# A change to a kernel

A Trainium2 kernel in raw Bass. Each change is traced through the code before it is run; then its result is given, and at the end why.

## The inputs

From the reference program:

~~~python
kernel_name = 'mk_perceiver_d4_seqx_r8_5e0c7f'
~~~

The reference program's inputs, by name, type and shape:

~~~text
x: float32 [128, 32, 128]
ctx_2048: float32 [128, 257, 256]
mask_BxS2_if0: int32 [128, 257]
L0_xattn_W_in: float32 [128, 128]
L0_xattn_b_in: float32 [128]
L0_xattn_g_res: float32 [128]
L0_xattn_g_init: float32 [256]
L0_attn_Wq: float32 [128, 128]
L0_attn_Wk: float32 [128, 32]
L0_attn_Wv: float32 [128, 32]
L0_attn_Wo: float32 [128, 128]
L0_ffn_w_q: float32 [128, 2048]
L0_ffn_bn_gamma: float32 [2048]
L0_ffn_bn_beta: float32 [2048]
L0_ffn_keys: float32 [8, 32, 2, 128]
L0_ffn_down_embed: float32 [1024, 128]
L0_ffn_up_embed: float32 [1024, 128]
L1_xattn_w_qkv: float32 [384, 128]
L1_xattn_w_proj: float32 [128, 128]
L1_xattn_b_proj: float32 [128]
L1_attn_W_in: float32 [128, 512]
L1_attn_conv_w: float32 [256, 1, 4]
L1_attn_W_x: float32 [256, 32]
L1_attn_W_dt: float32 [16, 256]
L1_attn_b_dt: float32 [256]
L1_attn_W_Bp: float32 [16, 256]
L1_attn_D_param: float32 [256]
L1_attn_W_out: float32 [256, 128]
L1_ffn_W_fc: float32 [512, 128]
L1_ffn_ln_w: float32 [512]
L1_ffn_ln_b: float32 [512]
L1_ffn_W_proj: float32 [128, 512]
L2_xattn_Wq: float32 [128, 1024]
L2_xattn_Wkv: float32 [256, 2048]
L2_xattn_null_kv: float32 [2, 64]
L2_xattn_Wout: float32 [1024, 128]
L2_xattn_ln_scale: float32 [128]
L2_xattn_ln_bias: float32 [128]
L2_attn_Wq: float32 [128, 128]
L2_attn_bq: float32 [128]
L2_attn_Wk: float32 [128, 128]
L2_attn_bk: float32 [128]
L2_attn_Wv: float32 [128, 128]
L2_attn_bv: float32 [128]
L2_attn_temperature: float32 [16, 1, 1]
L2_ffn_w1: float32 [512, 128]
L2_ffn_b1: float32 [512]
L2_ffn_w2: float32 [128, 512]
L2_ffn_b2: float32 [128]
L3_xattn_W_in: float32 [128, 128]
L3_xattn_b_in: float32 [128]
L3_xattn_g_res: float32 [128]
L3_xattn_g_init: float32 [256]
L3_attn_Wf: float32 [128, 1, 1]
L3_attn_Wi: float32 [128, 1, 1]
L3_attn_Wh: float32 [128, 1, 1]
L3_ffn_W_lin: float32 [128, 128]
L3_ffn_b_lin: float32 [128]
L3_ffn_gate_w: float32 [8, 128]
L3_ffn_left: float32 [8, 128, 4]
L3_ffn_right: float32 [8, 4, 128]
~~~

## The kernel

This version passes the check below. Parts that the changes do not touch are left out, as marked.

~~~python
from contextlib import ExitStack
import concourse.bass as bass
import numpy as np
from concourse import mybir
F32 = mybir.dt.float32
BF16 = mybir.dt.bfloat16
I32 = mybir.dt.int32
U32 = mybir.dt.uint32
ALU = mybir.AluOpType
ACT = mybir.ActivationFunctionType
X = mybir.AxisListType.X
XY = mybir.AxisListType.XY
ds = bass.ds
B, SEQ, D = 128, 32, 128
CTX, CD = 257, 256
P = 128
BT = P // SEQ
TILES = B * SEQ // P
HEADS = 16
G = 4
# ... lines 21 to 41 left out
    scale = 1.0 / np.sqrt(hd)
# ... lines 43 to 46 left out
    lag = np.where((k >= j) & (k // SEQ == j // SEQ), k - j, 0)
# ... lines 48 to 52 left out
        self.nc, self.dram, self.sems = nc, dram, []
# ... lines 54 to 60 left out
        self.psum = ctx.enter_context(nc.psum_tensor("psum", [P, 8, 512], F32))
    def c(self, name):
        return self.const[:, CONST_AT[name]:CONST_AT[name] + CONST_WIDTHS[name]]
    def sem(self, name):
        handle = self.nc.alloc_semaphore(name=name)
        self.sems.append(handle)
        return handle
# ... lines 68 to 72 left out
    def __init__(self, core, stage, name, S, bank, transposed=True, rms=False, pack=1):
        nc = core.nc
        self.core, self.nc, self.S, self.bank, self.rms, self.pack = core, nc, S, bank, rms, pack
        sb = lambda n, w: stage.enter_context(nc.sbuf_tensor(f"{name}_front_{n}_sb", [P, S, w], F32))
# ... lines 77 to 79 left out
            self.xnT = sb("xnT", P)
        self.moments, self.rstd_done, self.normed, self.turned, self.xnT_done = (
            core.sem(f"{name}_front_{n}") for n in ("moments", "rstd_done", "normed", "turned", "xnT_done"))
    def streams(self, only):
        return range(self.S) if only is None else range(only, only + 1)
    def dve_moments(self, dve, n, only=None):
        dve.drain()
        for s in self.streams(only):
            self.nc.vector.bn_stats(self.stats[:, s, :], self.core.x[:, ds(n + s, 1), :])
        dve.drain()
        for s in self.streams(only):
            self.nc.vector.bn_aggr(self.mv[:, s, :], self.stats[:, s, :]).then_inc(self.moments, 1)
    def pool_rstd(self, pool, n, only=None):
        streams = self.streams(only)
        lo, hi, count = streams[0], streams[-1] + 1, len(streams)
        var = self.mv[:, lo:hi, 1:2]
        column = lambda k: self.var[:, lo:hi, k:k + 1]
        spread_s = lambda t: t[:, :].rearrange("p (s a) -> p s a", a=1).to_broadcast([P, count, 1])
        eps, half = spread_s(self.core.eps), spread_s(self.core.half)
        pool.wait_ge(self.moments, n + hi)
        self.nc.gpsimd.tensor_tensor(column(0), var, eps, ALU.add)
        if self.rms:
            pool.drain()
            self.nc.gpsimd.tensor_tensor(column(1), column(0), eps, ALU.mult)
            pool.drain()
            self.nc.gpsimd.tensor_tensor(column(0), column(1), var, ALU.add)
        pool.drain()
        self.nc.gpsimd.tensor_tensor(self.rstd[:, lo:hi, :], column(0), half, ALU.pow).then_inc(self.rstd_done, count)
    def dve_normalise(self, dve, n, only=None):
        for s in self.streams(only):
            dve.wait_ge(self.rstd_done, n + s + 1)
            self.nc.vector.tensor_scalar(self.xn[:, s, :], self.core.x[:, ds(n + s, 1), :], self.mv[:, s, 0:1],
                                         self.rstd[:, s, :], ALU.subtract, ALU.mult).then_inc(self.normed, 1)
    def pe_transpose(self, pe, n, only=None):
        for s in self.streams(only):
            pe.wait_ge(self.normed, n + s + 1)
            self.nc.tensor.transpose(self.bank(s)[:, 0:P], self.xn[:, s, :],
                                     self.core.c("ident")).then_inc(self.turned, 1)
    def act_copy(self, act, n, only=None):
# ... lines 119 to 123 left out
def load(eng, items, sem):
    for dst, src in items:
        eng.dma_start(dst, src).then_inc(sem, 16)
    return 16 * len(items)
def add_to_x(core, t, update):
    return core.nc.vector.tensor_tensor(core.x[:, ds(t, 1), :], core.x[:, ds(t, 1), :], update, ALU.add)
def over_steps(eng, steps, step):
    with eng.Fori(0, steps - 1) as it:
        step(it, True)
    step(steps - 1, False)
# ... lines 134 to 143 left out
    nc, dram = core.nc, core.dram
    LOADS = 4
    with ExitStack() as st:
        sb = lambda n, shape, dt=F32: st.enter_context(nc.sbuf_tensor(f"start_{n}", shape, dt))
# ... lines 148 to 161 left out
        halves = sb("halves", [P, TILES])
# ... lines 163 to 259 left out
def depool_cross(core, name):
    nc, dram = core.nc, core.dram
    S, PACK = 8, 4
    with ExitStack() as st:
        sb = lambda n, shape, dt=F32: st.enter_context(nc.sbuf_tensor(f"{name}_{n}", shape, dt))
# ... lines 265 to 271 left out
        front = Front(core, st, name, S, lambda s: core.psum[:, s // PACK, s % PACK * P:s % PACK * P + P], rms=True,
                      pack=PACK)
        out = lambda u: core.psum[:, 2 + u, :].rearrange("p (s d) -> p s d", d=D)
        w_in, w_done, copied, patch_done, x_b_done, out_done, added = (core.sem(f"{name}_{n}") for n in (
            "w_in", "w_done", "copied", "patch_done", "x_b_done", "out_done", "added"))
        block = st.enter_context(nc.Block())
        U = S // PACK
# ... lines 279 to 288 left out
            def step(it, more):
                for u in range(U):
                    pool.wait_ge(out_done, it * U + u + 1)
                    nc.gpsimd.tensor_tensor(patch[:, 4 * u:4 * u + 4, :], core.ctx_n[:, ds(it * S + 4 * u, PACK), :], g4,
                                            ALU.mult).then_inc(patch_done, 1)
                for u in range(U):
                    pool.wait_ge(added, it * U + u + 1)
                    nc.gpsimd.tensor_tensor(x_b[:, 4 * u:4 * u + 4, :], core.x[:, ds(it * S + 4 * u, PACK), :], b4,
                                            ALU.add).then_inc(x_b_done, 1)
                if more:
                    front.pool_rstd(pool, (it + 1) * S)
# ... lines 300 to 312 left out
            def step(it, more):
                if more:
                    front.dve_moments(dve, (it + 1) * S)
                    dve.wait_ge(front.turned, (it + 1) * S)
                    front.dve_normalise(dve, (it + 1) * S)
                for u in range(U):
                    dve.wait_ge(out_done, (it + 1) * U + u + 1)
                    x = core.x[:, ds(it * S + 4 * u, PACK), :]
                    dve.wait_ge(x_b_done, it * U + u + 1)
                    nc.vector.tensor_tensor(x, x_b[:, 4 * u:4 * u + 4, :], out(u), ALU.add).then_inc(added, 1)
# ... lines 323 to 347 left out
    nc, dram = core.nc, core.dram
    W = 4
    with ExitStack() as st:
        sb = lambda n, shape, dt=F32: st.enter_context(nc.sbuf_tensor(f"{name}_{n}", shape, dt))
# ... lines 352 to 366 left out
        front = Front(core, st, name, W, bank_a)
# ... lines 368 to 389 left out
            def step(t, j, live):
                if live(3):
                    normalise(t - 3, (j - 3) % W)
                if live(-1):
                    front.pool_rstd(pool, t + 1 - (j + 1) % W, only=(j + 1) % W)
                if live(1):
                    mask(t - 1, (j - 1) % W)
# ... lines 397 to 400 left out
            def turn_copy(t, s):
                act.wait_ge(turned, t + 1)
                nc.scalar.copy(probT[:, s, :, :], bank_a(s).rearrange("p (b w) -> p b w", b=BT)).then_inc(probT_done, 1)
# ... lines 404 to 413 left out
            def step(t, j, live):
                if live(0):
                    front.act_copy(act, t - j, only=j)
                if live(3):
                    turn_copy(t - 3, (j - 3) % W)
                if live(0):
                    v_copy(t, j)
                if live(3):
                    mix_copy(t - 3, (j - 3) % W)
                if live(2):
                    exp(t - 2, (j - 2) % W)
# ... lines 425 to 475 left out
            def project(t, s):
                pe.wait_ge(front.xnT_done, t + 1)
                for f in range(4):
                    nc.tensor.matmul(bank_b(s)[:, f * P:(f + 1) * P], w_qk[:, f, :], front.xnT[:, s, :], start=True, stop=True)
                for b in range(BT):
                    for g in range(G):
                        last = nc.tensor.matmul(bank_a(s)[32 * g:32 * g + 32, b * 32:(b + 1) * 32],
                                                front.xnT[:, s, b * 32:(b + 1) * 32], w_v[:, g, :], start=True, stop=True)
                last.then_inc(projected, 1)
# ... lines 485 to 490 left out
            def turn(t, s):
                pe.wait_ge(normal, t + 1)
                for b in range(BT):
                    last = nc.tensor.transpose(bank_a(s)[:, b * P:(b + 1) * P],
                                               prob[:, s, b * G:(b + 1) * G, :].rearrange("p g k -> p (g k)"), core.c("ident"))
                last.then_inc(turned, 1)
# ... lines 497 to 508 left out
            def step(t, j, live):
                if live(0):
                    if live(4):
                        pe.wait_ge(added, t - 3)
                    front.pe_transpose(pe, t - j, only=j)
                if live(3):
                    turn(t - 3, (j - 3) % W)
                if live(0):
                    project(t, j)
                if live(3):
                    mix(t - 3, (j - 3) % W)
                    out(t - 3, (j - 3) % W)
                if live(1):
                    score(t - 1, (j - 1) % W)
            pe.wait_ge(w_in, 16 * (2 + G))
            pipelined(pe, W, -1, 4, step)
def product_key_experts(core, name):
    nc, dram = core.nc, core.dram
    H, K, TOP, KG = 8, 32, 8, 16
    E = K * K
    with ExitStack() as outer:
        keep = lambda n, shape, dt=F32: outer.enter_context(nc.sbuf_tensor(f"{name}_{n}", shape, dt))
# ... lines 531 to 536 left out
        S, RING = 2, 4
        sb = keep
# ... lines 539 to 545 left out
        bias = sb("bias", [P, S, H])
# ... lines 547 to 558 left out
        front = Front(core, outer, f"{name}2", S, lambda s: core.psum[:, 7, 0:P])
# ... lines 560 to 635 left out
        def _(dve):
# ... lines 637 to 641 left out
            def tops(s, groups):
                for g in groups:
                    ins = nc.vector.max(top[:, s, g, :], sims[:, s, g, :])
# ... lines 645 to 760 left out
def query_keys(core, name, w_sim, b_sim, down, up, experts_in):
    nc, dram = core.nc, core.dram
    S, KG, K = 4, 16, 32
    TOKENS = B * SEQ
    with ExitStack() as st:
        sb = lambda n, shape, dt=F32: st.enter_context(nc.sbuf_tensor(f"{name}_keys_{n}", shape, dt))
# ... lines 767 to 780 left out
        halves = sb("halves", [P, KG])
        front = Front(core, st, f"{name}1", S, None, transposed=False)
# ... lines 783 to 803 left out
        def _(dve):
# ... lines 805 to 818 left out
            for k in range(4):
                ins = nc.vector.tensor_tensor(spread_w[:, k * 512:(k + 1) * 512], w_q[:, k * 512:(k + 1) * 512],
# ... lines 821 to 871 left out
def context_attention(core, name):
    nc, dram = core.nc, core.dram
    KEYS = CTX + SEQ
    scale = 8 ** -0.5
    with ExitStack() as outer:
        keep = lambda n, shape, dt=F32: outer.enter_context(nc.sbuf_tensor(f"{name}_{n}", shape, dt))
# ... lines 878 to 883 left out
        w_in, v_sent = core.sem(f"{name}_w_in"), core.sem(f"{name}_v_sent")
# ... lines 885 to 987 left out
        def _(act):
            def exps(t, b):
                for g in range(G):
                    act.wait_ge(maxed, (t * BT + b) * G + g + 1)
                    ins = nc.scalar.activation(prob[:, b % 2, g, :], scores(g), ACT.Exp, bias=nmax[:, b % 2, g:g + 1],
                                               accum_out=total[:, b % 2, g:g + 1])
                ins.then_inc(exped, 1)
            def tile(t, before, last):
                for b in range(BT):
# ... lines 997 to 1001 left out
                    nc.scalar.copy(endT[:, b % 2, :, :], turned_end).then_inc(end_copied, 1)
            act.wait_ge(zeroed, 1)
# ... lines 1004 to 1043 left out
        def _(pe):
            def score(t, b):
                pe.wait_ge(k_in[b], (t + 1) * 16)
                pe.wait_ge(prepared, t * BT + b + 1)
                for g in range(G):
                    rows = slice(32 * g, 32 * g + 32)
                    ins = nc.tensor.matmul(scores(g), q_bd[rows, b % 2, :, :].rearrange("p j w -> p (j w)"),
                                           k_all[rows, b, :], start=True, stop=True)
                ins.then_inc(scored, 1)
            def turn(t, b):
                n = t * BT + b
                turns = lambda k: [nc.tensor.transpose(turned_bank(k)[:, g, :], prob[:, b % 2, g, k * P:(k + 1) * P],
                                                       core.c("ident")) for g in range(G)][-1]
                pe.wait_ge(copied1, n + 1)
                turns(1).then_inc(turned1, 1)
                pe.wait_ge(copied0, n + 1)
                turns(0).then_inc(turned0, 1)
                pe.wait_ge(end_copied, n + 1)
                pe.wait_ge(ended, n + 1)
                for s in range(2):
                    ins = nc.tensor.transpose(turned_end[:, s, :],
                                              end[:, b % 2, 2 * s:2 * s + 2, :].rearrange("p g k -> p (g k)"), core.c("ident"))
                ins.then_inc(turned_tail, 1)
            def project(t):
                nc.tensor.matmul(OUT, attnT[:, :], w_proj[:, :], start=True, stop=False)
                nc.tensor.matmul(OUT, core.ones[0:1, :], b_proj[:, :], start=False, stop=True).then_inc(out_done, 1)
            def mix_values(t, b, before):
# ... lines 1071 to 1086 left out
                for g in range(G):
                    ins = nc.tensor.matmul(mix(g), v_end[:, g % 2, b, g // 2, :], endT[:, b % 2, g // 2, :],
                                           start=False, stop=True)
                ins.then_inc(mixed, 1)
# ... lines 1091 to 1100 left out
            pe.sem_inc(scored, BT)
            pe.sem_inc(spread_out, 2)
            pe.sem_inc(mixed, 2)
            for done in (copied0, copied1, end_copied):
                pe.sem_inc(done, 1)
# ... lines 1106 to 1111 left out
def own_qkv(core, name, qT, kT, v, v_rows, v_sent, scale, w_in, w_proj, b_proj):
    nc, dram = core.nc, core.dram
    S, U = 8, 2
    with ExitStack() as st:
        w = st.enter_context(nc.sbuf_tensor(f"{name}_w", [D, 3 * D], F32))
        front = Front(core, st, name, S, lambda s: core.psum[:, s // 4, s % 4 * P:s % 4 * P + P], pack=4)
        made, q_done, kv_done = (core.sem(f"{name}_own_{n}") for n in ("made", "q_done", "kv_done"))
# ... lines 1119 to 1133 left out
        def _(act):
            with act.Fori(0, TILES // S) as it:
                front.act_copy(act, it * S)
                for u in range(U):
                    act.wait_ge(made, it * U + u + 1)
                    nc.scalar.activation(qT[:, ds(it * S + 4 * u, 4), :], tiles(core.psum[:, 2 + u, :]), ACT.Copy,
                                         scale=scale).then_inc(q_done, 1)
# ... lines 1141 to 1149 left out
        @block.tensor
        def _(pe):
            pe.wait_ge(w_in, 48)
            pe.sem_inc(q_done, U)
            with pe.Fori(0, TILES // S) as it:
                front.pe_transpose(pe, it * S)
                for u in range(U):
                    xnT = front.xnT[:, 4 * u:4 * u + 4, :].rearrange("p s w -> p (s w)")
                    pe.wait_ge(front.xnT_done, it * S + 4 * u + 4)
                    pe.wait_ge(q_done, it * U + u + 1)
                    nc.tensor.matmul(core.psum[:, 2 + u, :], w[:, 0:D], xnT, start=True, stop=True)
                    nc.tensor.matmul(core.psum[:, 4 + u, :], w[:, D:2 * D], xnT, start=True, stop=True)
                    for s in range(4):
                        last = nc.tensor.matmul(core.psum[:, 6 + u, s * P:(s + 1) * P], front.xnT[:, 4 * u + s, :],
                                                w[:, 2 * D:3 * D], start=True, stop=True)
# ... lines 1165 to 1343 stand in the diff
    C = H // P
    with ExitStack() as st:
        sb = lambda n, shape, dt=F32: st.enter_context(nc.sbuf_tensor(f"{name}_{n}", shape, dt))
        w_fc = sb("w_fc", [D, H])
        w_proj = sb("w_proj", [P, C, D])
        ln_w = sb("ln_w", [P, C])
        ln_b = sb("ln_b", [P, C])
        row = sb("row", [1, D])
        mass = sb("mass", [P, 2])
        limit = sb("limit", [P, 2, 2])
        low = sb("low", [P, H])
        h = sb("h", [P, S, H])
        hT = sb("hT", [P, S, C, P])
        h_stats, h_mv = sb("h_stats", [P, S, 6]), sb("h_mv", [P, S, 2])
        h_var, h_rstd = sb("h_var", [P, S, 1]), sb("h_rstd", [P, S, 1])
        bank_a = lambda s: core.psum[:, 2 * s, :]
        bank_b = lambda s: core.psum[:, 2 * s + 1, :]
        front = Front(core, st, name, S, bank_a)
        (w_in, masses, summed, w_done, row_made, row_done, wide, gelued, h_moments, h_rstd_done, h_normed, turned,
         hT_done, out_done, added) = (core.sem(f"{name}_{n}") for n in (
# ... lines 1364 to 1371 left out
        def _(pool):
            def step(it, more):
                n = it * S
                for s in range(S):
                    pool.wait_ge(h_moments, n + s + 1)
                    nc.gpsimd.tensor_tensor(h_var[:, s, :], h_mv[:, s, 1:2], core.eps[:, :], ALU.add)
                pool.drain()
                for s in range(S):
                    nc.gpsimd.tensor_tensor(h_rstd[:, s, :], h_var[:, s, :], core.half[:, :],
                                            ALU.pow).then_inc(h_rstd_done, 1)
                if more:
                    front.pool_rstd(pool, n + S)
# ... lines 1384 to 1386 left out
        def _(act):
            act.wait_ge(row_made, 1)
            nc.scalar.copy(row[:, :], core.psum[0:1, 6, 0:D]).then_inc(row_done, 1)
            with act.Fori(0, TILES // S) as it:
# ... lines 1391 to 1395 left out
                for s in range(S):
                    act.wait_ge(turned, n + s + 1)
                    nc.scalar.copy(hT[:, s, :, :], bank_a(s).rearrange("p (c w) -> p c w", c=C)).then_inc(hT_done, 1)
        @block.vector
        def _(dve):
# ... lines 1401 to 1420 left out
            def step(it, more):
                n = it * S
                for s in range(S):
                    dve.wait_ge(gelued, n + s + 1)
                    nc.vector.bn_stats(h_stats[:, s, :], h[:, s, :])
                dve.drain()
                for s in range(S):
                    nc.vector.bn_aggr(h_mv[:, s, :], h_stats[:, s, :]).then_inc(h_moments, 1)
                for s in range(S):
                    dve.wait_ge(h_rstd_done, n + s + 1)
                    nc.vector.tensor_scalar(h[:, s, :], h[:, s, :], h_mv[:, s, 0:1], h_rstd[:, s, :], ALU.subtract,
                                            ALU.mult).then_inc(h_normed, 1)
                if more:
                    front.dve_moments(dve, n + S)
                    front.dve_normalise(dve, n + S)
                for s in range(S):
                    dve.wait_ge(out_done, n + s + 1)
                    add_to_x(core, n + s, bank_b(s)[:, 0:D]).then_inc(added, 1)
# ... lines 1439 to 1442 left out
        def _(pe):
# ... lines 1444 to 1451 left out
            pe.sem_inc(added, S)
            pe.wait_ge(row_done, 1)
            with pe.Fori(0, TILES // S) as it:
                n = it * S
                front.pe_transpose(pe, n)
                for s in range(S):
                    pe.wait_ge(added, n + s + 1)
                    pe.wait_ge(front.xnT_done, n + s + 1)
                    nc.tensor.matmul(bank_b(s), front.xnT[:, s, :], w_fc[:, :], start=True, stop=True).then_inc(wide, 1)
                for s in range(S):
# ... lines 1462 to 1465 left out
                    last.then_inc(turned, 1)
# ... lines 1467 to 1472 left out
def wide_context_attention(core, name):
    with ExitStack() as outer:
        keep = lambda n, shape, dt=F32: outer.enter_context(core.nc.sbuf_tensor(f"{name}_{n}", shape, dt))
# ... lines 1476 to 1479 left out
        xnT = keep("xnT", [D, TILES, P])
# ... lines 1481 to 1485 left out
def fold_weights(core, name, m_h, u_h, w_null, v_null, last_rows):
    nc, dram = core.nc, core.dram
    F = 64
    with ExitStack() as st:
        sb = lambda n, shape, dt=F32: st.enter_context(nc.sbuf_tensor(f"{name}_{n}", shape, dt))
# ... lines 1491 to 1494 left out
        rows = sb("rows", [B, HEADS, D])
        rows_made, rows_done, rows_out = (core.sem(f"{name}_{n}") for n in ("rows_made", "rows_done", "rows_out"))
        qk_in, vo_in, diag_done, m_made, m_out, u_made, u_out, null_made = (core.sem(f"{name}_{n}") for n in (
# ... lines 1498 to 1569 left out
def transposed_tokens(core, name, xnT, w_null, null_tok):
    nc = core.nc
    S, U = 8, 2
    with ExitStack() as st:
        front = Front(core, st, name, S, lambda s: core.psum[:, s // 4, s % 4 * P:s % 4 * P + P], transposed=False, pack=4)
# ... lines 1575 to 1606 left out
def wide_attention(core, name, st, m_h, u_h, v_null, last_rows, xnT, null_tok):
    nc, dram = core.nc, core.dram
# ... lines 1609 to 1612 left out
    sb = lambda n, shape, dt=F32: st.enter_context(nc.sbuf_tensor(f"{name}_{n}", shape, dt))
# ... lines 1614 to 1636 left out
     lastT_done, mixed, mix_out, tail_in, out_done, z_copied, z_done, z_used) = (core.sem(f"{name}_{n}") for n in (
         "ln_in", "zeroed", "q_made", "q_out", "null_first", "null_rest", "scored", "maxed", "exped",
         "scaled", "turned", "probT_done", "lastT_done", "mixed", "mix_out", "tail_in", "out_done", "z_copied",
         "z_done", "z_used"))
# ... lines 1641 to 1722 left out
    def _(act):
        def exps(t, u):
            s = u % 2
            act.wait_ge(maxed, t * UNITS + u + 1)
            for g in range(2):
                ins = nc.scalar.activation(prob[:, s, g, :], scores(s)[:, g, :], ACT.Exp,
                                           bias=nmax[:, s, g:g + 1], accum_out=total[:, s, g:g + 1])
# ... lines 1730 to 1879 left out
def folded_attention(core, name):
    nc, dram = core.nc, core.dram
    S = 4
    CH = S * BT
    with ExitStack() as st:
        sb = lambda n, shape, dt=F32: st.enter_context(nc.sbuf_tensor(f"{name}_{n}", shape, dt))
# ... lines 1886 to 1889 left out
        bias = sb("bias", [P, 3 * D])
# ... lines 1891 to 1893 left out
        rows = sb("rows", [P, 2, 3, CH, SEQ])
# ... lines 1895 to 1905 left out
        front = Front(core, st, name, S, bank_a)
# ... lines 1907 to 1935 left out
                def step(it, more):
                    if more:
                        front.dve_moments(dve, (it + 1) * S)
                        dve.wait_ge(front.turned, (it + 1) * S)
                        front.dve_normalise(dve, (it + 1) * S)
                    for s in range(S):
                        dve.wait_ge(projected, it * S + s + 1)
                        nc.vector.tensor_tensor(qkv[:, ds(it * S + s, 1), :, :].rearrange("p t f d -> p (t f d)"),
                                                bank_b(s)[:, 0:3 * D], bias[:, :], ALU.add).then_inc(qkv_done, 1)
# ... lines 1945 to 2069 left out
def quantised_ffn(core, name):
    nc, dram = core.nc, core.dram
    S, H = 4, 512
    C = H // P
    ROUND = 1.5 * 2.0 ** 23
    with ExitStack() as st:
        sb = lambda n, shape, dt=F32: st.enter_context(nc.sbuf_tensor(f"{name}_{n}", shape, dt))
# ... lines 2077 to 2093 left out
        scale = sb("scale", [P, 2])
# ... lines 2095 to 2098 left out
        front = Front(core, st, name, S, bank_a, transposed=False)
# ... lines 2100 to 2120 left out
        def _(act):
            with act.Fori(0, TILES // S) as it:
# ... lines 2123 to 2126 left out
                for s in range(S):
                    act.wait_ge(wide, n + s + 1)
                    nc.scalar.activation(h[:, ds(n + s, 1), :], bank_b(s), ACT.Gelu,
                                         scale=scale[:, 0:1]).then_inc(gelued, 1)
# ... lines 2131 to 2256 left out
def min_gru(core, name):
    nc, dram = core.nc, core.dram
    S, U = 8, 2
    N = S // U * P
    with ExitStack() as st:
        sb = lambda n, shape, dt=F32: st.enter_context(nc.sbuf_tensor(f"{name}_{n}", shape, dt))
        w = sb("w", [D, 3])
        neg = sb("neg", [D, 3])
        soft = sb("soft", [P, U, 2, N])
# ... lines 2266 to 2272 left out
        bank = lambda s: core.psum[:, s // 4, s % 4 * P:s % 4 * P + P]
        front = Front(core, st, name, S, bank, pack=4)
        unit = lambda u: front.xnT[:, u * 4:u * 4 + 4, :].rearrange("p s w -> p (s w)")
        (w_in, signed, softs, diffs, gates, states, out_done) = (core.sem(f"{name}_{n}") for n in (
            "w_in", "signed", "softs", "diffs", "gates", "states", "out_done"))
# ... lines 2278 to 2307 left out
        def _(dve):
            dve.wait_ge(w_in, 16)
            nc.vector.tensor_scalar(neg[:, :], w[:, :], -1.0, None, ALU.mult)
            def step(it, more):
# ... lines 2312 to 2356 left out
def lora_experts(core, name):
    nc, dram = core.nc, core.dram
    S, E, R = 4, 8, 4
    with ExitStack() as st:
        sb = lambda n, shape, dt=F32: st.enter_context(nc.sbuf_tensor(f"{name}_{n}", shape, dt))
# ... lines 2362 to 2365 left out
        gate = sb("gate", [P, S, E])
# ... lines 2367 to 2375 left out
        front = Front(core, st, name, S, bank_a)
        (w_in, gated, shifted, exped, weighted, turned, narrowT_done, out_done) = (core.sem(f"{name}_{n}") for n in (
# ... lines 2378 to 2388 left out
        def _(act):
            with act.Fori(0, TILES // S) as it:
# ... lines 2391 to 2396 left out
                for s in range(S):
                    act.wait_ge(turned, n + s + 1)
                    nc.scalar.copy(narrowT[:, s, :], bank_a(s)[0:E * R, 0:P]).then_inc(narrowT_done, 1)
        @block.vector
        def _(dve):
            def step(it, more):
# ... lines 2403 to 2448 left out
        def _(pe):
            pe.wait_ge(w_in, 64)
            with pe.Fori(0, TILES // S) as it:
                n = it * S
                front.pe_transpose(pe, n)
                for s in range(S):
                    pe.wait_ge(front.xnT_done, n + s + 1)
                    nc.tensor.matmul(bank_a(s)[:, P:P + E + E * R], front.xnT[:, s, :], w_gate[:, :], start=True,
                                     stop=True).then_inc(gated, 1)
                for s in range(S):
                    pe.wait_ge(weighted, n + s + 1)
                    nc.tensor.transpose(bank_a(s)[0:E * R, 0:P],
                                        narrow[:, s, :, :].rearrange("p e r -> p (e r)"),
                                        core.c("ident")).then_inc(turned, 1)
# ... lines 2463 to 2468 left out
def finish(core):
    nc = core.nc
    stored = core.sem("stored")
# ... lines 2472 to 2478 left out
        core = Core(nc, dram, ctx)
# ... lines 2480 to 2499 left out
def layouts(v):
# ... lines 2501 to 2513 left out
    a["L0_ffn_w_q"] = v["L0_ffn_w_q"]
    a["L0_ffn_w_q_T"] = v["L0_ffn_w_q"].T.reshape(16, P, D).transpose(1, 0, 2)
    a["L0_ffn_keys"] = v["L0_ffn_keys"].transpose(3, 2, 0, 1).reshape(P, 16, 32)
    a["L0_ffn_gamma"] = v["L0_ffn_bn_gamma"].reshape(16, P).T
    a["L0_ffn_beta"] = v["L0_ffn_bn_beta"].reshape(16, P).T
    a["L0_ffn_down_T"] = v["L0_ffn_down_embed"].T
    a["L0_ffn_up"] = v["L0_ffn_up_embed"].reshape(8, P, D).transpose(1, 0, 2)
    a["ctx_T"] = v["ctx_2048"].transpose(0, 2, 1)
    qk_rows, v_by_half = np.split(v["L1_xattn_w_qkv"], [2 * D])
    a["L1_xattn_w_qkv_T"] = np.concatenate([qk_rows, v_by_half.reshape(2, 2, 32, D).transpose(1, 0, 2, 3).reshape(D, D)]).T
    a["L1_xattn_w_proj_T"] = v["L1_xattn_w_proj"].T
    a["L1_xattn_b_proj"] = v["L1_xattn_b_proj"].reshape(1, D)
    halves = lambda t: t.reshape(2, P, -1).transpose(1, 0, 2)
    a["L1_attn_W_in"] = v["L1_attn_W_in"].reshape(D, 4, P)
    a["L1_attn_W_x"] = halves(v["L1_attn_W_x"])
# ... lines 2529 to 2535 stand in the diff
    a["L1_ffn_W_proj_T"] = v["L1_ffn_W_proj"].T.reshape(4, P, D).transpose(1, 0, 2)
    a["L1_ffn_ln_w"] = v["L1_ffn_ln_w"].reshape(4, P).T
    a["L1_ffn_ln_b"] = v["L1_ffn_ln_b"].reshape(4, P).T
    F = 64
    heads = lambda w: w.reshape(-1, HEADS, F).transpose(2, 1, 0)
    a["L2_xattn_WqT"] = heads(v["L2_xattn_Wq"])
    a["L2_xattn_WkT"] = heads(v["L2_xattn_Wkv"][:, 0:HEADS * F])
    a["L2_xattn_WvT"] = heads(v["L2_xattn_Wkv"][:, HEADS * F:])
    a["L2_xattn_Wo"] = v["L2_xattn_Wout"].reshape(HEADS, F, D).transpose(1, 0, 2)
    a["L2_xattn_null_kv_T"] = v["L2_xattn_null_kv"].T
    a["L2_xattn_ln_scale"] = v["L2_xattn_ln_scale"].reshape(1, D)
    a["L2_xattn_ln_bias"] = v["L2_xattn_ln_bias"].reshape(1, D)
    a["L2_xattn_ctx_last_T"] = v["ctx_2048"][:, CTX - 1, :].T.reshape(2, P, B).transpose(1, 0, 2)
    a["L2_attn_Wqkv"] = np.concatenate([v[f"L2_attn_W{f}"] for f in "qkv"], axis=1)
# ... lines 2550 to 2567 left out
    dram = {k: nc.dram_tensor(f"{k}_dram", a.shape, mybir.dt.from_np(a.dtype), kind="ExternalInput").ap()
            for k, a in arrays.items()}
# ... lines 2570 to 2573 left out
~~~

## The check

Each version is built for the chip and then run in the instruction-level simulator with its race detector on. The run must end, and the outputs must be finite and agree with the reference within bounds. A version can fail by a data race, a semaphore race, a deadlock, NaN or inf, wrong values, a read of memory that it has not written, or a refusal by the build. The simulator fills memory that was never written with NaN and refuses most reads of bytes that still belong to an earlier tile.

## Change 1, to the kernel above

~~~diff
--- before.py
+++ after.py
@@ -1165,179 +1165,212 @@
                     last.then_inc(made, 1)
 def gated_scan(core, name):
     nc, dram = core.nc, core.dram
-    V, W, C, N = 2, 4, 2, 512
-    S = V * W
-    R = 16
+    W, C, N, R = 4, 2, 512, 16
+    STEPS = TILES // W
+    TAPS = 4
+    TOP = 1.0
     with ExitStack() as st:
         sb = lambda n, shape, dt=F32: st.enter_context(nc.sbuf_tensor(f"{name}_{n}", shape, dt))
         w_in = sb("w_in", [D, 2 * C, P])
-        w_x = sb("w_x", [P, C, 2 * R])
-        w_dt = sb("w_dt", [2 * R, C, P])
-        w_bp = sb("w_bp", [2 * R, C, P])
+        taps = sb("taps", [D, TAPS, C, P])
+        w_u = sb("w_u", [D, TAPS, C, P])
+        w_x = sb("w_x", [P, C, G, 2 * R])
+        w_low = sb("w_low", [P, P])
         w_out = sb("w_out", [P, C, D])
-        taps = sb("taps", [P, C, 4])
         b_dt = sb("b_dt", [P, C])
+        below = sb("below", [P, C])
         skip = sb("skip", [P, C])
-        conv = sb("conv", [P, V, C, N])
-        u = sb("u", [P, V, C, N])
-        z = sb("z", [P, V, C, N])
-        low = sb("low", [2 * R, V, N])
-        soft = sb("soft", [P, V, C, N])
-        dt = sb("dt", [P, V, C, N])
-        ub = sb("ub", [P, V, C, N])
-        y = sb("y", [P, V, C, N])
-        bank = lambda v, k: core.psum[:, 4 * v + k, :]
-        in_bank = (1, 2, 3, 0)
-        b_bank = (3, 0)
-        front = Front(core, st, name, S, lambda s: bank(s // W, 0)[:, s % W * P:(s % W + 1) * P], transposed=False)
-        xnT = sb("xnT", [D, V, N])
-        (wts_in, zeroed, in_done, conv_first, conv_done, u_done, low_made, low_done, dt_made, b_made, soft_done, y_done,
-         out_done) = (core.sem(f"{name}_{n}") for n in (
-             "wts_in", "zeroed", "in_done", "conv_first", "conv_done", "u_done", "low_made", "low_done", "dt_made",
-             "b_made", "soft_done", "y_done", "out_done"))
-        z_made, z_out, dt_read, added = (core.sem(f"{name}_{n}") for n in ("z_made", "z_out", "dt_read", "added"))
+        u = sb("u", [P, 3, C, N])
+        z = sb("z", [P, 3, C, N])
+        low = sb("low", [P, 2, N])
+        soft = sb("soft", [P, 2, C, N])
+        ub = sb("ub", [P, C, N])
+        y = sb("y", [P, 2, C, N])
+        xnT = sb("xnT", [D, 2, N])
+        x_bank, low_bank = core.psum[:, 0, :], core.psum[:, 1, :]
+        u_bank, z_bank, dt_bank = (lambda c, k=k: core.psum[:, k + c, :] for k in (2, 4, 6))
+        front = Front(core, st, name, W, lambda s: x_bank[:, s * P:(s + 1) * P], transposed=False)
+        (cleared, wts_in, scaled, u_made, u_done, z_made, z_done, low_made, low_done, dt_made, b_made, soft_in, soft_done,
+         ub_done, y_done, out_done, added) = (core.sem(f"{name}_{n}") for n in (
+             "cleared", "wts_in", "scaled", "u_made", "u_done", "z_made", "z_done", "low_made", "low_done", "dt_made",
+             "b_made", "soft_in", "soft_done", "ub_done", "y_done", "out_done", "added"))
         block = st.enter_context(nc.Block())
         seqs = lambda t: t.rearrange("p (b t) -> p b t", t=SEQ)
-        STEPS = TILES // S
+        within = lambda t: 0 <= t < STEPS
         @block.sync
         def _(sp):
-            sp.wait_ge(zeroed, 1)
-            load(sp, [(w_in[:, :, :], dram[f"{name}_W_in"]), (w_x[:, :, :], dram[f"{name}_W_x"]),
-                      (w_dt[0:R, :, :], dram[f"{name}_W_dt"]), (w_bp[R:2 * R, :, :], dram[f"{name}_W_Bp"]),
-                      (w_out[:, :, :], dram[f"{name}_W_out"]), (taps[:, :, :], dram[f"{name}_conv_w"]),
+            load(sp, [(w_in[:, :, :], dram[f"{name}_W_in"]),
+                      (taps[:, :, :, :].rearrange("p a c w -> p (a c w)"), dram[f"{name}_taps"].to_broadcast([D, TAPS * C * P])),
+                      (w_out[:, :, :], dram[f"{name}_W_out"]),
                       (b_dt[:, :], dram[f"{name}_b_dt"]), (skip[:, :], dram[f"{name}_D_param"])], wts_in)
+            load(sp, [(w_x[:, :, g, :], dram[f"{name}_W_x"]) for g in range(G)], wts_in)
+            sp.wait_ge(cleared, 1)
+            for c in range(C):
+                load(sp, [(w_low[32 * c:32 * c + R, :], dram[f"{name}_W_dt"][:, c, :]),
+                          (w_low[64 + 32 * c + R:96 + 32 * c, :], dram[f"{name}_W_Bp"][:, c, :])], wts_in)
+        WEIGHTS = 16 * (5 + G + 2 * C)
         @block.gpsimd
         def _(pool):
-            nc.gpsimd.memset(w_dt[:, :, :], 0.0)
-            nc.gpsimd.memset(w_bp[:, :, :], 0.0).then_inc(zeroed, 1)
-            with pool.Fori(0, STEPS) as it:
-                front.pool_rstd(pool, it * S)
+            nc.gpsimd.memset(w_low[:, :], 0.0).then_inc(cleared, 1)
+            front.pool_rstd(pool, 0)
+            pool.wait_ge(wts_in, WEIGHTS)
+            for a in range(TAPS):
+                nc.gpsimd.tensor_tensor(w_u[:, a, :, :], w_in[:, 0:C, :], taps[:, a, :, :], ALU.mult)
+            nc.gpsimd.tensor_scalar(below[:, :], b_dt[:, :], -1.0, TOP, ALU.mult, ALU.add).then_inc(scaled, 1)
+            for t in range(1, STEPS):
+                front.pool_rstd(pool, t * W)
         @block.scalar
         def _(act):
-            act.wait_ge(wts_in, 128)
-            with act.Fori(0, STEPS) as it:
-                for v in range(V):
-                    act.wait_ge(front.turned, it * S + (v + 1) * W)
-                    nc.scalar.copy(xnT[:, v, :], bank(v, 0)).then_inc(front.xnT_done, 1)
-                n = it * V * C
-                for v in range(V):
-                    for c in range(C):
-                        act.wait_ge(in_done, n + v * C + c + 1)
-                        nc.scalar.activation(conv[:, v, c, :], bank(v, 1 + c), ACT.Copy,
-                                             scale=taps[:, c, 3:4]).then_inc(conv_first, 1)
-                for v in range(V):
-                    act.wait_ge(z_made, it * V + v + 1)
-                    for c in range(C):
-                        ins = nc.scalar.activation(z[:, v, c, :], bank(v, in_bank[C + c]), ACT.Silu)
-                    ins.then_inc(z_out, 1)
-                for v in range(V):
-                    for c in range(C):
-                        act.wait_ge(conv_done, n + v * C + c + 1)
-                        nc.scalar.activation(u[:, v, c, :], conv[:, v, c, :], ACT.Silu).then_inc(u_done, 1)
-                for v in range(V):
-                    act.wait_ge(low_made, it * V + v + 1)
-                    nc.scalar.copy(low[:, v, :], bank(v, 0)[0:2 * R, :]).then_inc(low_done, 1)
-                for v in range(V):
-                    for c in range(C):
-                        act.wait_ge(dt_read, n + v * C + c + 1)
-                        nc.scalar.activation(soft[:, v, c, :], bank(v, 1 + c), ACT.Abs, bias=b_dt[:, c:c + 1])
+            def turn_copy(t):
+                act.wait_ge(front.turned, (t + 1) * W)
+                nc.scalar.copy(xnT[:, t % 2, :], x_bank).then_inc(front.xnT_done, 1)
+            def low_copy(t):
+                act.wait_ge(low_made, t + 1)
+                nc.scalar.copy(low[:, t % 2, :], low_bank).then_inc(low_done, 1)
+            def shortfall(t):
+                if t >= 2:
+                    act.wait_ge(y_done, t - 1)
+                for c in range(C):
+                    act.wait_ge(dt_made, t * C + c + 1)
+                    nc.scalar.activation(soft[:, t % 2, c, :], dt_bank(c), ACT.Relu, scale=-1.0,
+                                         bias=below[:, c:c + 1]).then_inc(soft_in, 1)
+            def softplus(t):
+                both = soft[:, t % 2, :, :]
                 act.drain()
-                for v in range(V):
-                    nc.scalar.activation(soft[:, v, :, :], soft[:, v, :, :], ACT.Exp, scale=-1.0)
+                nc.scalar.activation(both, both, ACT.Exp, scale=-1.0, bias=TOP)
                 act.drain()
-                for v in range(V):
-                    nc.scalar.activation(soft[:, v, :, :], soft[:, v, :, :], ACT.Ln, bias=1.0).then_inc(soft_done, 1)
+                nc.scalar.activation(both, both, ACT.Ln, bias=1.0).then_inc(soft_done, 1)
+            def gates(t):
+                if t >= 3:
+                    act.wait_ge(y_done, t - 2)
+                for c in range(C):
+                    act.wait_ge(u_made, t * C + c + 1)
+                    nc.scalar.activation(u[:, t % 3, c, :], u_bank(c), ACT.Silu).then_inc(u_done, 1)
+                for c in range(C):
+                    act.wait_ge(z_made, t * C + c + 1)
+                    nc.scalar.activation(z[:, t % 3, c, :], z_bank(c), ACT.Silu).then_inc(z_done, 1)
+            act.wait_ge(scaled, 1)
+            for t in range(-1, STEPS + 2):
+                if within(t - 2):
+                    shortfall(t - 2)
+                if within(t - 1):
+                    low_copy(t - 1)
+                if within(t + 1):
+                    turn_copy(t + 1)
+                if within(t - 2):
+                    softplus(t - 2)
+                if within(t):
+                    gates(t)
         @block.vector
         def _(dve):
-            dve.wait_ge(wts_in, 128)
-            def step(it, more):
-                n = it * V * C
-                for v in range(V):
-                    for tap in range(3):
-                        lag = 3 - tap
-                        for c in range(C):
-                            if tap == 0:
-                                dve.wait_ge(conv_first, n + v * C + c + 1)
-                            nc.vector.scalar_tensor_tensor(
-                                seqs(conv[:, v, c, :])[:, :, lag:], seqs(bank(v, 1 + c))[:, :, 0:SEQ - lag],
-                                taps[:, c, tap:tap + 1], seqs(conv[:, v, c, :])[:, :, lag:], ALU.mult, ALU.add)
-                        dve.drain()
-                    dve.sem_inc(conv_done, C)
-                for v in range(V):
-                    for c in range(C):
-                        dve.wait_ge(dt_made, n + v * C + c + 1)
-                        nc.vector.tensor_scalar(dt[:, v, c, :], bank(v, 1 + c), b_dt[:, c:c + 1], 0.0,
-                                                ALU.add, ALU.max).then_inc(dt_read, 1)
-                    for c in range(C):
-                        dve.wait_ge(b_made, n + v * C + c + 1)
-                        nc.vector.tensor_tensor(ub[:, v, c, :], u[:, v, c, :], bank(v, b_bank[c]), ALU.mult)
-                    dve.drain()
-                if more:
-                    front.dve_moments(dve, (it + 1) * S)
-                    front.dve_normalise(dve, (it + 1) * S)
-                for v in range(V):
-                    dve.wait_ge(soft_done, it * V + v + 1)
-                    nc.vector.tensor_tensor(dt[:, v, :, :], dt[:, v, :, :], soft[:, v, :, :], ALU.add)
-                    dve.drain()
-                    nc.vector.tensor_scalar(dt[:, v, :, :], dt[:, v, :, :], 1e-4, 1.0, ALU.max, ALU.min)
-                    dve.drain()
-                    nc.vector.tensor_scalar(dt[:, v, :, :], dt[:, v, :, :], -1.0, 1.0, ALU.mult, ALU.add)
-                    dve.drain()
-                    nc.vector.memset(dt[:, v, :, :].rearrange("p c (b t) -> p (c b) t", t=SEQ)[:, :, 0:1], 0.0)
-                    dve.drain()
-                    for c in range(C):
-                        nc.vector.tensor_tensor_scan(y[:, v, c, :], dt[:, v, c, :], ub[:, v, c, :], 0.0, ALU.mult, ALU.add)
-                    dve.drain()
-                    for c in range(C):
-                        nc.vector.scalar_tensor_tensor(y[:, v, c, :], u[:, v, c, :], skip[:, c:c + 1], y[:, v, c, :],
-                                                       ALU.mult, ALU.add)
-                    dve.drain()
-                    nc.vector.tensor_tensor(y[:, v, :, :], y[:, v, :, :], z[:, v, :, :], ALU.mult).then_inc(y_done, 1)
-                for v in range(V):
-                    dve.wait_ge(out_done, it * V + v + 1)
-                    x = core.x[:, ds(it * S + v * W, W), :]
-                    nc.vector.tensor_tensor(x, x, bank(v, 3).rearrange("p (t w) -> p t w", w=D),
-                                            ALU.add).then_inc(added, 1)
+            def driven(t):
+                for c in range(C):
+                    dve.wait_ge(b_made, t * C + c + 1)
+                    ins = nc.vector.tensor_tensor(ub[:, c, :], u[:, t % 3, c, :], u_bank(c), ALU.mult)
+                    ins.then_inc(ub_done, 1)
+            def scan(t):
+                a, out = soft[:, t % 2, :, :], y[:, t % 2, :, :]
+                dve.wait_ge(soft_done, t + 1)
+                nc.vector.tensor_scalar(a, a, 1e-4, 1.0, ALU.max, ALU.min)
+                dve.drain()
+                nc.vector.tensor_scalar(a, a, -1.0, 1.0, ALU.mult, ALU.add)
+                dve.drain()
+                nc.vector.memset(a.rearrange("p c (b t) -> p (c b) t", t=SEQ)[:, :, 0:1], 0.0)
+                dve.drain()
+                for c in range(C):
+                    nc.vector.tensor_tensor_scan(out[:, c, :], a[:, c, :], ub[:, c, :], 0.0, ALU.mult, ALU.add)
+                dve.drain()
+                for c in range(C):
+                    nc.vector.scalar_tensor_tensor(out[:, c, :], u[:, t % 3, c, :], skip[:, c:c + 1], out[:, c, :],
+                                                   ALU.mult, ALU.add)
+                dve.drain()
+                dve.wait_ge(z_done, (t + 1) * C)
+                nc.vector.tensor_tensor(out, out, z[:, t % 3, :, :], ALU.mult).then_inc(y_done, 1)
+            def add(t):
+                dve.wait_ge(out_done, t + 1)
+                x = core.x[:, t * W:(t + 1) * W, :]
+                nc.vector.tensor_tensor(x, x, x_bank.rearrange("p (t w) -> p t w", w=D), ALU.add).then_inc(added, 1)
             front.dve_moments(dve, 0)
             front.dve_normalise(dve, 0)
-            over_steps(dve, STEPS, step)
+            dve.wait_ge(wts_in, WEIGHTS)
+            for t in range(-1, STEPS + 4):
+                if within(t - 4):
+                    add(t - 4)
+                if within(t - 2):
+                    driven(t - 2)
+                if within(t + 2):
+                    front.dve_moments(dve, (t + 2) * W)
+                    dve.wait_ge(front.turned, (t + 2) * W)
+                    front.dve_normalise(dve, (t + 2) * W)
+                if within(t - 2):
+                    scan(t - 2)
         @block.tensor
         def _(pe):
-            pe.wait_ge(wts_in, 128)
-            pe.sem_inc(added, V)
-            with pe.Fori(0, STEPS) as it:
-                n = it * V * C
-                front.pe_transpose(pe, it * S)
-                for v in range(V):
-                    pe.wait_ge(added, it * V + v + 1)
-                    pe.wait_ge(front.xnT_done, it * V + v + 1)
-                    for m in range(2 * C):
-                        ins = nc.tensor.matmul(bank(v, in_bank[m]), w_in[:, m, :], xnT[:, v, :], start=True, stop=True)
-                        if m < C:
-                            ins.then_inc(in_done, 1)
-                    ins.then_inc(z_made, 1)
-                for v in range(V):
-                    pe.wait_ge(z_out, it * V + v + 1)
-                    pe.wait_ge(u_done, n + v * C + C)
+            def reduce(t):
+                pe.wait_ge(u_done, (t + 1) * C)
+                for c in range(C):
+                    last = nc.tensor.matmul(low_bank, w_x[:, c, :, :].rearrange("p g r -> p (g r)"), u[:, t % 3, c, :],
+                                            start=(c == 0), stop=(c == C - 1))
+                last.then_inc(low_made, 1)
+            def turn(t):
+                if t >= 1:
+                    pe.wait_ge(front.xnT_done, t)
+                if t >= 5:
+                    pe.wait_ge(added, t - 4)
+                front.pe_transpose(pe, t * W)
+            def convolve(t):
+                pe.wait_ge(front.xnT_done, t + 1)
+                if t >= 2:
+                    pe.wait_ge(ub_done, (t - 1) * C)
+                for c in range(C):
+                    for lag in range(TAPS):
+                        last = nc.tensor.matmul(seqs(u_bank(c))[:, :, lag:], w_u[:, TAPS - 1 - lag, c, :],
+                                                seqs(xnT[:, t % 2, :])[:, :, 0:SEQ - lag], start=(lag == 0),
+                                                stop=(lag == TAPS - 1))
+                    last.then_inc(u_made, 1)
+            def gate(t):
+                for c in range(C):
+                    nc.tensor.matmul(z_bank(c), w_in[:, C + c, :], xnT[:, t % 2, :], start=True, stop=True).then_inc(z_made, 1)
+            def widen(t):
+                pe.wait_ge(low_done, t + 1)
+                if t >= 1:
+                    pe.wait_ge(soft_in, t * C)
+                if t + 1 < STEPS:
+                    pe.wait_ge(u_done, (t + 2) * C)
+                for c in range(C):
+                    rows = slice(32 * c, 32 * c + 32)
+                    nc.tensor.matmul(dt_bank(c), w_low[rows, :], low[rows, t % 2, :], start=True, stop=True).then_inc(dt_made, 1)
+                for c in range(C):
+                    rows = slice(64 + 32 * c, 96 + 32 * c)
+                    nc.tensor.matmul(u_bank(c), w_low[rows, :], low[rows, t % 2, :], start=True, stop=True).then_inc(b_made, 1)
+            def project(t):
+                pe.wait_ge(y_done, t + 1)
+                if t >= 1:
+                    pe.wait_ge(added, t)
+                for k in range(W):
                     for c in range(C):
-                        last = nc.tensor.matmul(bank(v, 0)[0:2 * R, :], w_x[:, c, :], u[:, v, c, :], start=(c == 0),
-                                                stop=(c == C - 1))
-                    last.then_inc(low_made, 1)
-                for v in range(V):
-                    pe.wait_ge(low_done, it * V + v + 1)
-                    for c in range(C):
-                        nc.tensor.matmul(bank(v, 1 + c), w_dt[:, c, :], low[:, v, :], start=True,
-                                         stop=True).then_inc(dt_made, 1)
-                    for c in range(C):
-                        nc.tensor.matmul(bank(v, b_bank[c]), w_bp[:, c, :], low[:, v, :], start=True,
-                                         stop=True).then_inc(b_made, 1)
-                for v in range(V):
-                    pe.wait_ge(y_done, it * V + v + 1)
-                    for t in range(W):
-                        for c in range(C):
-                            last = nc.tensor.matmul(bank(v, 3)[:, t * P:(t + 1) * P], y[:, v, c, t * P:(t + 1) * P],
-                                                    w_out[:, c, :], start=(c == 0), stop=(c == C - 1))
-                    last.then_inc(out_done, 1)
+                        last = nc.tensor.matmul(x_bank[:, k * P:(k + 1) * P], y[:, t % 2, c, k * P:(k + 1) * P],
+                                                w_out[:, c, :], start=(c == 0), stop=(c == C - 1))
+                last.then_inc(out_done, 1)
+            pe.wait_ge(wts_in, WEIGHTS)
+            pe.wait_ge(scaled, 1)
+            for t in range(-1, STEPS + 3):
+                if within(t - 1):
+                    reduce(t - 1)
+                if within(t + 1):
+                    turn(t + 1)
+                if within(t):
+                    convolve(t)
+                if within(t - 3):
+                    if t + 1 < STEPS:
+                        pe.wait_ge(front.xnT_done, t + 2)
+                    project(t - 3)
+                if within(t):
+                    if t >= 1:
+                        pe.wait_ge(z_done, t * C)
+                    gate(t)
+                if within(t - 1):
+                    widen(t - 1)
 def ternary_ffn(core, name):
     nc, dram = core.nc, core.dram
     S, H = 4, 512
@@ -2529,7 +2562,7 @@
     a["L1_attn_W_dt"] = v["L1_attn_W_dt"].reshape(16, 2, P)
     a["L1_attn_W_Bp"] = v["L1_attn_W_Bp"].reshape(16, 2, P)
     a["L1_attn_W_out"] = halves(v["L1_attn_W_out"])
-    a["L1_attn_conv_w"] = halves(v["L1_attn_conv_w"].reshape(2 * P, 4))
+    a["L1_attn_taps"] = v["L1_attn_conv_w"].reshape(2 * P, 4).T.reshape(1, 4 * 2 * P)
     a["L1_attn_b_dt"] = v["L1_attn_b_dt"].reshape(2, P).T
     a["L1_attn_D_param"] = v["L1_attn_D_param"].reshape(2, P).T
     a["L1_ffn_W_fc_T"] = v["L1_ffn_W_fc"].T
~~~

### Trace

1. Hunks in order.
 - Constants: `W, C, N, R = 4, 2, 512, 16`, `STEPS = TILES // W`; B=128, SEQ=32 and P=128 give TILES=32, so STEPS=8.
 - Buffers: new `w_u`, `w_low`, `below`; `u`, `z` with 3 slots; `low`, `soft`, `y`, `xnT` with 2; `ub` with 1.
 - PSUM: x bank 0, low 1, u 2-3, z 4-5, dt 6-7.
 - Sync: 5 + 4 + 4 loads on `wts_in`. Pool: memset, folded tap weights, `below`, rstd for each tile.
 - ACT, DVE, PE: unrolled software pipelines replace the `Fori` loops.
 - Layout: `L1_attn_taps`, [1, 1024], replaces `conv_w`.

2. Weights. `WEIGHTS = 16 * (5 + G + 2 * C)` = 16*13 = 208, which equals the 13 loads, and every waiter asks for the full total. `w_low` is cleared before its loads by `sp.wait_ge(cleared, 1)`. For c=1 the loads fill rows 32-47 and 112-127; the remaining rows are zero from the memset. The tap array is (tap, c, p), as `w_u[:, a, :, :]` expects, and lag uses tap `TAPS - 1 - lag`, as the removed code did. Matmul rows start at 0, 32, 64 and 96, which the Trainium skill's tensor engine page lists as legal start partitions.

3. Arithmetic. `below` = 1 - b_dt; Relu of (below - raw) followed by exp(1 - s) is exp(min(1, raw + b_dt)), and Ln with bias 1 gives the softplus of that. Softplus(1) is about 1.31, above the clamp at 1.0, so capping changes nothing after `ALU.min`. The values agree.

4. Bank 0. At PE index L the order is turn(L+1), then project(L-3). turn(5), at L=4, follows project(0) at L=3 and waits `added` >= 1. project(1), at L=4, waits `front.xnT_done` >= 6, so tile 5 has been copied out, and `added` >= 1. At L=7 there is no new turn. At L=10, project(7) waits `added` >= 7. Bank 0 is ordered throughout.

5. `xnT`, `low`, bank 1. turn_copy(3) overwrites slot 1, read by convolve(1) and gate(1) at L=1; it waits for turn(3) at L=2, and matmuls complete in program order. reduce(t) at L=t+1 follows widen(t-1), which waited `low_done` >= t. low_copy(t) waits for reduce(t), later on PE than widen(t-2). All three close.

6. SBUF rings. shortfall(t) waits `y_done` >= t-1, so scan(t-2) has left its `soft` slot. gates(t) waits `y_done` >= t-2, so scan(t-3) has left its `u` and `z` slots. scan(t) writes `y[t % 2]` after add(t-2) waited `out_done` >= t-1. `ub` has one slot, but scan drains after reading it and driven runs on the same engine. `xn` is protected by `dve.wait_ge(front.turned, (t + 2) * W)`. Banks 4-5 are protected by `pe.wait_ge(z_done, t * C)`, banks 6-7 by `pe.wait_ge(soft_in, t * C)`.

7. Can the pipelines block? Middle trip, index 4: PE turn(5) needs normed tile 5 (DVE index 3) and `added` 1 (DVE index 4, fed by project(0) at PE index 3). convolve(4) needs `ub_done` 6, from driven(2) at DVE index 4, fed by widen(2) at PE index 3. project(1) needs scan(1) at DVE index 3, whose `soft_done` comes from ACT index 3. widen(3) needs gates(4) for u, fed by convolve(4) earlier in that PE trip. ACT index 4 needs `dt_made` from PE index 3, then reduce(3) and turn(5), both before the PE's waits on its results. No cycle appears.

8. Banks 2-3, middle trip. They carry conv results of convolve(t), read by ACT gates(t), then B products of widen(t-1), read by DVE driven(t-1). At L=4: convolve(4) waits `ub_done` >= 6, so driven(2) is finished; widen(3) then waits `u_done` >= 10, so gates(4) has read. The guard against overwriting the previous B product is thus in convolve, `pe.wait_ge(ub_done, (t - 1) * C)`, not in widen. The question is what guards the trip without a convolve.

9. Banks 2-3, last trips.
 - L=7: convolve(7) waits `ub_done` >= 12, covering driven(0) to driven(5). widen(6) waits `u_done` >= 16 and writes the B product of tile 6 to banks 2-3.
 - L=8: reduce(7) waits `u_done` >= 16. There is no turn(9), convolve(8) or gate(8).
 - L=8, project(5): waits `y_done` >= 6 and `added` >= 5.
 - L=8, widen(7): waits `low_done` >= 8 and `soft_in` >= 14; `if t + 1 < STEPS` is false. It then writes banks 6-7 and banks 2-3.
 No wait here names `ub_done` >= 14, the completion of driven(6).

10. Could another wait imply driven(6)? DVE index 8 runs add(4), then driven(6), then scan(6).
 - `added` 5 comes from add(4), which is before driven(6).
 - `y_done` 6 comes from scan(5) at index 7.
 - `soft_in` 14 comes from shortfall(6) on ACT, which needs `dt_made` 14 from widen(6) and `y_done` >= 5.
 - `low_done` 8 comes from low_copy(7), which needs only `low_made` 8 after that.
 - `u_done` 16 comes from gates(7), which needs `y_done` >= 5.
 None lies after driven(6). The read `u[:, t % 3, c, :], u_bank(c), ALU.mult` of tile 6 is unordered with the matmul into `u_bank(c)` of widen(7). Once add(4) signals, PE may run project(5) and both dt matmuls and reach bank 2 while DVE is still in driven(6). The suspicion holds. The Trainium skill's PSUM page says that two engines on one bank and quadrant at once collide rather than being arbitrated.

11. Opening trips: convolve(1) has no `ub_done` wait, but reduce(0) just before it waited `u_done` >= 2 and no B product exists yet. widen(0) waits `u_done` >= 4. Only the tail is open.

12. Pool: `scaled` rides on the last Pool instruction, after the four `w_u` products; completion joins all eight cores and the queue is FIFO, so PE sees `w_u` complete.

13. Weighing. Weights, arithmetic, legality, rings and liveness close. The one fault is the missing order between driven(6) and widen(7) on banks 2-3; it is missing on every schedule, whatever the timing, and a race detector should report it. If the read happens to finish first the values would be right, so wrong values rank below. The forecast is a data race in PSUM near the end of the gated scan.

Verdict before the run: it fails with a data race (chance of passing: 6 in 100).

### Result

The version failed with a data race.

~~~text
PsumBankConflict: PSUM bank conflict (core 0): PE WRITE(psum) and the earlier DVE READ(psum) both use PSUM bank 2, partitions 0-31, and nothing orders them: the earlier instruction is DVE instruction #3782 and engine PE is only synchronized with DVE instructions through #3781.
Prior Instruction I-6566 : DVE TensorTensor wait:S[L1_attn_b_made]>=13 out=[dt.float32@L1_attn_ub_set:[[1024, 128], [1, 512]]] in=[dt.float32@L1_attn_u_set:[[3072, 128], [1, 512]], dt.float32@psum_set+1024:[[4096, 128], [1, 512]]] op=AluOpType.mult  update:S[L1_attn_ub_done]++1
Current Instruction I-6927 :  PE Matmult out=[dt.float32@psum_set+1024:[[4096, 128], [1, 512]]] in=[dt.float32@L1_attn_low_set+66048:[[1024, 32], [1, 512]], dt.float32@L1_attn_w_low_set+8192:[[128, 32], [1, 128]]] start_tensor_calc=True stop_tensor_calc=True tile_size=(32, 128) tile_position=(64, 0)  update:S[L1_attn_b_made]++1
~~~

## Trying a fix

Steps 9 and 10 found it: `b_made` >= 13 marks `driven(6)`, c=0, reading bank 2. `low_set+66048` is row 64, slot 1, so the matmul is `widen(7)`'s. It needs `ub_done` >= 14, placed in `widen` because no `convolve` runs there.

~~~diff
--- before.py
+++ after.py
@@ -1341,4 +1341,6 @@
                     rows = slice(32 * c, 32 * c + 32)
                     nc.tensor.matmul(dt_bank(c), w_low[rows, :], low[rows, t % 2, :], start=True, stop=True).then_inc(dt_made, 1)
+                if t >= 1:
+                    pe.wait_ge(ub_done, t * C)
                 for c in range(C):
                     rows = slice(64 + 32 * c, 96 + 32 * c)
~~~

The wait makes `driven(t - 1)` finish both bank reads before `widen(t)` overwrites them. For t = 1 to 6 `convolve(t + 1)` already waits for the same count. For t = 7 the count 14 comes from `driven(6)`, which needs only `widen(6)` and `add(4)`, both fed by PE index 7, so no cycle appears. No space changes. The remaining risk is a second fault hidden by the first, such as values outside the bounds. Chance of passing: 92 in 100.

The patched version passed the check.

The pass confirms the ordering of `u_bank` in the simulator; the patched version was not run on a chip. The patch cures the fault; what goes is only the overlap of `widen(7)`'s two `u_bank` matmuls with `driven(6)`, while `project(5)` and the two `dt_bank` matmuls may still overlap it. Two readings need correcting. Slot 1 fits every odd t, so "so the matmul is `widen(7)`'s" needs the later-trip order too. "needs only `widen(6)` and `add(4)`" omits `scan(5)`, earlier in DVE's queue; `project(5)` already waits for it, so still no cycle appears.

## Why change 1 failed

The rule is the message's bank rule, which the Trainium skill's PSUM page shares: TensorE and VectorE on one bank and quadrant at once collide, and the read can return wrong data. Before the change, `pe.wait_ge(added, it * V + v + 1)` and `pe.wait_ge(y_done, it * V + v + 1)` kept later writes behind the reads of the B product. On the chip this read could be spoiled too, depending on timing (not run).

The trace in hindsight. The forecast was right, by the true cause. Steps 9 and 10 decided it and hold.

Step 12 is false in "`scaled` rides on the last Pool instruction": `front.pool_rstd(pool, t * W)` for t from 1 to 7 follows it. Its conclusion stands, since the increment still follows the four `w_u` products.

The patched version's pass bears out, in the simulator, the liveness, arithmetic and ring checks of steps 2 to 7. How early PE would reach bank 2, as step 10 pictures it, was not measured.

To carry over. When a software pipeline reuses a PSUM bank for two products and one stage's wait guards another stage's write, run the tail trips where the guarding stage no longer executes, and check that some wait still covers the last reader.
